# Output stage: a four-slot ring for the result tile, with result stores and style reloads moved from the sync queue to the scalar queue

A Trainium2 kernel in raw Bass, reviewed for correctness before it was run.

## The reference

~~~python
import numpy as np
import jax
import jax.numpy as jnp
def _softmax(x, axis=-1):
    return jax.nn.softmax(x, axis=axis)
def _gelu(x):
    return jax.nn.gelu(x, approximate=True)
def _silu(x):
    return jax.nn.silu(x)
def _sigmoid(x):
    return jax.nn.sigmoid(x)
def _layernorm(x, axis=-1, eps=1e-05):
    m = jnp.mean(x, axis=axis, keepdims=True)
    v = jnp.var(x, axis=axis, keepdims=True)
    return (x - m) / jnp.sqrt(v + eps)
def _scatter_add(tgt, idx, src, axis=0):
    return tgt.at[idx].add(src)
def _segment_sum(src, seg, n):
    return jax.ops.segment_sum(src, seg, n)
kernel_name = 'mk_cond_seq_d2_seqx_r2_78c132'
def setup_inputs(seed: int=0):
    np.random.seed(seed)
    _w = jnp.asarray
    def _rec_inputs():
        import jax
        import jax.numpy as jnp
        _rk = jax.random.key(seed)
        x = 7.22e-05 + 1 * jax.random.normal(jax.random.fold_in(_rk, 1), (4, 1024, 512), jnp.float32)
        _lenS = 1024 - jax.random.randint(jax.random.fold_in(_rk, 7), (4,), 0, max(1, 1024 // 4) + 1, jnp.int32)
        _lenS2 = 1024 - jax.random.randint(jax.random.fold_in(_rk, 8), (4,), 0, max(1, 1024 // 4) + 1, jnp.int32)
        cond_1024 = 0.0061147 + 1.02565 * jax.random.normal(jax.random.fold_in(_rk, 11), (4, 512), jnp.float32)
        return (x, cond_1024)
    x, cond_1024 = _rec_inputs()
    def _L0_cond_setup():
        import jax, jax.numpy as jnp
        import numpy as np
        DIM = 512
        FF_MULT = 2
        EPS = 1e-06
        def _ln(x):
            mu = jnp.mean(x, axis=-1, keepdims=True)
            var = jnp.mean(jnp.square(x - mu), axis=-1, keepdims=True)
            return (x - mu) * jax.lax.rsqrt(var + EPS)
        key = jax.random.key(seed)
        ks = jax.random.split(key, 12)
        b, n, d = (4, 1024, DIM)
        h = FF_MULT * d
        s = lambda fan_in: 1.0 / np.sqrt(fan_in)
        return {'x': jax.random.normal(ks[0], (b, n, d), jnp.float32), 't': jax.random.normal(ks[1], (b, d), jnp.float32), 'ada_w': jax.random.normal(ks[2], (d, 6 * d), jnp.float32) * s(d), 'ada_b': jnp.zeros((6 * d,), jnp.float32), 'ssm_w1': jax.random.normal(ks[3], (d, d), jnp.float32) * s(d), 'ssm_b1': jnp.zeros((d,), jnp.float32), 'ssm_w2': jax.random.normal(ks[4], (d, d), jnp.float32) * s(d), 'ssm_b2': jnp.zeros((d,), jnp.float32), 'ff_w1': jax.random.normal(ks[5], (d, h), jnp.float32) * s(d), 'ff_b1': jnp.zeros((h,), jnp.float32), 'ff_w2': jax.random.normal(ks[6], (h, d), jnp.float32) * s(h), 'ff_b2': jnp.zeros((d,), jnp.float32)}
    _L0_cond_all = _L0_cond_setup()
    _L0_cond_in = {k: v for k, v in _L0_cond_all.items() if k in ('ada_w', 'ada_b', 'ssm_w1', 'ssm_b1', 'ssm_w2', 'ssm_b2', 'ff_w1', 'ff_b1', 'ff_w2', 'ff_b2')}
    del _L0_cond_all
    def _L1_cond_setup():
        import jax, jax.numpy as jnp
        import numpy as np
        EPS = 1e-05
        def _sln(h, w, ln_g, ln_b, Wg, bg, Wb, bb):
            mu = jnp.mean(h, axis=-1, keepdims=True)
            var = jnp.mean((h - mu) ** 2, axis=-1, keepdims=True)
            ln = (h - mu) / jnp.sqrt(var + EPS) * ln_g + ln_b
            gamma = (w @ Wg.T + bg)[:, None, :]
            beta = (w @ Wb.T + bb)[:, None, :]
            return gamma * ln + beta
        key = jax.random.key(seed)
        ks = jax.random.split(key, 20)
        B, N, D = (4, 512, 512)
        F = 4 * D
        s = lambda fan: 1.0 / np.sqrt(fan)
        inp = {'hidden': jax.random.normal(ks[0], (B, N, D), jnp.float32), 'w': jax.random.normal(ks[1], (B, D), jnp.float32), 'ln_g': jnp.ones((D,), jnp.float32), 'ln_b': jnp.zeros((D,), jnp.float32), 'Wg': jax.random.normal(ks[2], (D, D), jnp.float32) * s(D), 'bg': jnp.zeros((D,), jnp.float32), 'Wb': jax.random.normal(ks[3], (D, D), jnp.float32) * s(D), 'bb': jnp.zeros((D,), jnp.float32), 'Wqkv': jax.random.normal(ks[4], (3 * D, D), jnp.float32) * s(D), 'bqkv': jnp.zeros((3 * D,), jnp.float32), 'Wp': jax.random.normal(ks[5], (D, D), jnp.float32) * s(D), 'bp': jnp.zeros((D,), jnp.float32), 'W1': jax.random.normal(ks[6], (F, D), jnp.float32) * s(D), 'b1': jnp.zeros((F,), jnp.float32), 'W2': jax.random.normal(ks[7], (D, F), jnp.float32) * s(F), 'b2': jnp.zeros((D,), jnp.float32), 'num_heads': 16}
        return inp
    _L1_cond_all = _L1_cond_setup()
    _L1_cond_in = {k: v for k, v in _L1_cond_all.items() if k in ('ln_g', 'ln_b', 'Wg', 'bg', 'Wb', 'bb', 'Wqkv', 'bqkv', 'Wp', 'bp', 'W1', 'b1', 'W2', 'b2')}
    del _L1_cond_all
    return {'x': x, 'cond_1024': cond_1024, 'L0_cond_ada_w': _L0_cond_in['ada_w'], 'L0_cond_ada_b': _L0_cond_in['ada_b'], 'L0_cond_ssm_w1': _L0_cond_in['ssm_w1'], 'L0_cond_ssm_b1': _L0_cond_in['ssm_b1'], 'L0_cond_ssm_w2': _L0_cond_in['ssm_w2'], 'L0_cond_ssm_b2': _L0_cond_in['ssm_b2'], 'L0_cond_ff_w1': _L0_cond_in['ff_w1'], 'L0_cond_ff_b1': _L0_cond_in['ff_b1'], 'L0_cond_ff_w2': _L0_cond_in['ff_w2'], 'L0_cond_ff_b2': _L0_cond_in['ff_b2'], 'L1_cond_ln_g': _L1_cond_in['ln_g'], 'L1_cond_ln_b': _L1_cond_in['ln_b'], 'L1_cond_Wg': _L1_cond_in['Wg'], 'L1_cond_bg': _L1_cond_in['bg'], 'L1_cond_Wb': _L1_cond_in['Wb'], 'L1_cond_bb': _L1_cond_in['bb'], 'L1_cond_Wqkv': _L1_cond_in['Wqkv'], 'L1_cond_bqkv': _L1_cond_in['bqkv'], 'L1_cond_Wp': _L1_cond_in['Wp'], 'L1_cond_bp': _L1_cond_in['bp'], 'L1_cond_W1': _L1_cond_in['W1'], 'L1_cond_b1': _L1_cond_in['b1'], 'L1_cond_W2': _L1_cond_in['W2'], 'L1_cond_b2': _L1_cond_in['b2']}
def reference(x, cond_1024, L0_cond_ada_w, L0_cond_ada_b, L0_cond_ssm_w1, L0_cond_ssm_b1, L0_cond_ssm_w2, L0_cond_ssm_b2, L0_cond_ff_w1, L0_cond_ff_b1, L0_cond_ff_w2, L0_cond_ff_b2, L1_cond_ln_g, L1_cond_ln_b, L1_cond_Wg, L1_cond_bg, L1_cond_Wb, L1_cond_bb, L1_cond_Wqkv, L1_cond_bqkv, L1_cond_Wp, L1_cond_bp, L1_cond_W1, L1_cond_b1, L1_cond_W2, L1_cond_b2):
    import jax
    import jax.numpy as jnp
    def _L0_cond_ref(x, t, ada_w, ada_b, ssm_w1, ssm_b1, ssm_w2, ssm_b2, ff_w1, ff_b1, ff_w2, ff_b2):
        import jax, jax.numpy as jnp
        import numpy as np
        DIM = 512
        FF_MULT = 2
        EPS = 1e-06
        def _ln(x):
            mu = jnp.mean(x, axis=-1, keepdims=True)
            var = jnp.mean(jnp.square(x - mu), axis=-1, keepdims=True)
            return (x - mu) * jax.lax.rsqrt(var + EPS)
        emb = jnp.dot(jax.nn.silu(t), ada_w) + ada_b
        shift_msa, scale_msa, gate_msa, shift_mlp, scale_mlp, gate_mlp = jnp.split(emb, 6, axis=-1)
        norm = _ln(x) * (1.0 + scale_msa[:, None]) + shift_msa[:, None]
        h = jax.nn.gelu(jnp.dot(norm, ssm_w1) + ssm_b1, approximate=False)
        ssm_out = jnp.dot(h, ssm_w2) + ssm_b2
        x = x + gate_msa[:, None] * ssm_out
        norm2 = _ln(x) * (1.0 + scale_mlp[:, None]) + shift_mlp[:, None]
        hf = jax.nn.gelu(jnp.dot(norm2, ff_w1) + ff_b1, approximate=True)
        ff_out = jnp.dot(hf, ff_w2) + ff_b2
        x = x + gate_mlp[:, None] * ff_out
        return x
    def _L1_cond_ref(hidden, w, ln_g, ln_b, Wg, bg, Wb, bb, Wqkv, bqkv, Wp, bp, W1, b1, W2, b2, num_heads):
        import jax, jax.numpy as jnp
        import numpy as np
        EPS = 1e-05
        def _sln(h, w, ln_g, ln_b, Wg, bg, Wb, bb):
            mu = jnp.mean(h, axis=-1, keepdims=True)
            var = jnp.mean((h - mu) ** 2, axis=-1, keepdims=True)
            ln = (h - mu) / jnp.sqrt(var + EPS) * ln_g + ln_b
            gamma = (w @ Wg.T + bg)[:, None, :]
            beta = (w @ Wb.T + bb)[:, None, :]
            return gamma * ln + beta
        B, N, D = hidden.shape
        hd = D // num_heads
        h = _sln(hidden, w, ln_g, ln_b, Wg, bg, Wb, bb)
        qkv = (h @ Wqkv.T + bqkv).reshape(B, N, num_heads, hd, 3)
        q = jnp.moveaxis(qkv[..., 0], 2, 1)
        k = jnp.moveaxis(qkv[..., 1], 2, 1)
        v = jnp.moveaxis(qkv[..., 2], 2, 1)
        energy = jnp.einsum('bhqd,bhkd->bhqk', q, k)
        att = jax.nn.softmax(energy, axis=-1) / D ** 0.5
        out = jnp.einsum('bhqk,bhkd->bhqd', att, v)
        out = jnp.moveaxis(out, 1, 2).reshape(B, N, D)
        out = out @ Wp.T + bp
        h1 = out + hidden
        h2 = _sln(h1, w, ln_g, ln_b, Wg, bg, Wb, bb)
        return h2 + h1
    x = _L0_cond_ref(x, cond_1024, L0_cond_ada_w, L0_cond_ada_b, L0_cond_ssm_w1, L0_cond_ssm_b1, L0_cond_ssm_w2, L0_cond_ssm_b2, L0_cond_ff_w1, L0_cond_ff_b1, L0_cond_ff_w2, L0_cond_ff_b2)
    x = _L1_cond_ref(x, cond_1024, L1_cond_ln_g, L1_cond_ln_b, L1_cond_Wg, L1_cond_bg, L1_cond_Wb, L1_cond_bb, L1_cond_Wqkv, L1_cond_bqkv, L1_cond_Wp, L1_cond_bp, L1_cond_W1, L1_cond_b1, L1_cond_W2, L1_cond_b2, 16)
    return x
_drawn_inputs = setup_inputs
def setup_inputs(seed=0):
    import zlib
    import numpy as np
    out = dict(_drawn_inputs(seed))
    spreads = {'L0_cond_ada_b': (0.0, 0.1),
     'L0_cond_ssm_b1': (0.0, 0.1),
     'L0_cond_ssm_b2': (0.0, 0.1),
     'L0_cond_ff_b1': (0.0, 0.1),
     'L0_cond_ff_b2': (0.0, 0.1),
     'L1_cond_ln_g': (1.0, 0.2),
     'L1_cond_ln_b': (0.0, 0.1),
     'L1_cond_bg': (0.0, 0.1),
     'L1_cond_bb': (0.0, 0.1),
     'L1_cond_bqkv': (0.0, 0.8),
     'L1_cond_bp': (0.0, 0.1),
     'L1_cond_b1': (0.0, 0.1),
     'L1_cond_b2': (0.0, 0.1)}
    factors = {}
    for name, (base, spread) in spreads.items():
        noise = np.random.default_rng([zlib.crc32(name.encode()), seed]).standard_normal(out[name].shape)
        drawn = base * np.exp(spread * noise) if base else spread * noise
        out[name] = jnp.asarray(drawn.astype(out[name].dtype))
    for name, factor in factors.items():
        out[name] = (out[name] * factor).astype(out[name].dtype)
    return out
~~~

## The kernel before

This version passed the check below.

Parts that the change does not touch are left out, as marked.

~~~python
from contextlib import ExitStack
import concourse.bass as bass
from concourse import mybir
P = 128
B, N, D = 4, 1024, 512
T = B * N
FF = 2 * D
H, HD = 16, 32
KT = D // P
FT = FF // P
CH = 512
NCH = T // CH
TT = CH // P
G = B * KT
HG = P // HD
KC = N // P
QH = N // CH
RING = 3
STACK_LOADS = 9
A_RING = 4
L0_EPS, L1_EPS = 1e-6, 1e-5
F32 = mybir.dt.float32
F32R = mybir.dt.float32r
ALU = mybir.AluOpType
ACT = mybir.ActivationFunctionType
AX = mybir.AxisListType
SHIFT_MSA, SCALE_MSA, GATE_MSA, SHIFT_MLP, SCALE_MLP, GATE_MLP, GAMMA, BETA, SLN_S, SLN_T, BIAS_MSA, BIAS_MLP = range(12)
ROW_ORDER = (GAMMA, BETA, SHIFT_MSA, SCALE_MSA, SHIFT_MLP, SCALE_MLP, GATE_MSA, GATE_MLP)
TURNED = (SCALE_MSA, SHIFT_MSA, SCALE_MLP, SHIFT_MLP, SLN_S, SLN_T)
SPREAD = (GATE_MLP, GATE_MSA, SLN_S, SLN_T, BIAS_MLP, BIAS_MSA)
SPREAD_ORDER = (SLN_S, SLN_T, GATE_MSA, BIAS_MSA, GATE_MLP, BIAS_MLP)
C_B1, C_FB1, C_BQ, C_BK = 0, KT, KT + FT, KT + FT + KT
NCOL = KT + FT + 2 * KT
R_B2, R_FB2, R_BV, R_BP = range(4)
HI, LO = 0, 1
TERMS = ((HI, HI), (HI, LO), (LO, HI))
# ... lines 37 to 48 left out
def early(nc, *specs):
    with ExitStack() as ctx:
        return [ctx.enter_context(nc.sbuf_tensor(*spec)) for spec in specs]
# ... lines 52 to 59 left out
def load_attended(eng, sh, s):
    for k in range(KT):
        eng.dma_start(sh.projection_a[s % A_RING][:, k].bitcast(F32),
                      sh.at_d[KT * (s // QH) + k, s % QH]).then_inc(sh.a_loaded[s % A_RING], 16)
def load_residual(eng, sh, s):
    eng.dma_start(sh.projection_x[s % A_RING], sh.x2_d[s * CH:(s + 1) * CH].rearrange("(t p) d -> p t d", p=P)).then_inc(sh.x_loaded[s % A_RING], 16)
def load_style(eng, sh, b):
    for i in range(2):
        eng.dma_start(sh.style[:, b % 2, i], sh.rows_d[2 + i, b].partition_broadcast(P)).then_inc(sh.st_loaded[b % 2], 16)
def project_chunk(pe, sh, s):
    a = sh.projection_a[s % A_RING]
    pe.wait_ge(sh.a_loaded[s % A_RING], 16 * KT * (s // A_RING + 1))
    for t in range(TT):
        acc = sh.ps[4 * (s % 2) + t]
# ... lines 74 to 83 left out
def setup_stage(nc, sh, x_in, cond_t, ada_w, wg_t, wb_t, row_bias, lngb, colpack, neg_mask, ident_in, weights):
    with ExitStack() as ctx:
        def sb(name, shape, dt=F32):
            return ctx.enter_context(nc.sbuf_tensor(name, shape, dt))
        def sem(name):
            return ctx.enter_context(nc.semaphore(name))
        SLOTS = 4
# ... lines 91 to 98 left out
        stats = sb("su_stats", [P, TT, 6])
        mv = sb("su_mv", [P, TT, 2])
        ve = sb("su_ve", [P, TT])
        rstd = sb("su_rstd", [P, TT])
        cond_loaded = sem("su_cond_loaded")
        consts_loaded = sem("su_consts_loaded")
# ... lines 105 to 122 left out
        def raw_view(n):
            return raw_weight(sh, weights, n)
        block = ctx.enter_context(nc.Block())
        @block.sync
        def _(sp):
            for n in range(8):
                if n >= SLOTS:
                    sp.wait_ge(row_ps_ready, n - SLOTS + 1)
                row = ROW_ORDER[n]
                src = ada_w[:, row * D:(row + 1) * D] if row < 6 else (wg_t if row == GAMMA else wb_t)
                sp.dma_start(mod_w[:, n % SLOTS], src.rearrange("(k p) n -> p k n", p=P)).then_inc(mod_w_loaded[n % SLOTS], 16)
                if n in (4, 5):
                    sp.dma_start(raw_view(n - 4), weights[n - 4]).then_inc(raw_loaded[n - 4], 16)
        @block.scalar
        def _(act):
            act.dma_start(cond[:], cond_t).then_inc(cond_loaded, 16)
# ... lines 139 to 148 left out
            for n in range(2):
                act.wait_ge(raw_loaded[n], 16)
                nc.scalar.copy(sh.w0[:, HI, n, :], sh.w0_raw[:, LO, n, :]).then_inc(w_hi, 1)
        @block.tensor
        def _(pe):
            def turn_rows():
# ... lines 155 to 163 left out
            for n, row in enumerate(ROW_ORDER):
# ... lines 165 to 168 left out
                pe.wait_ge(mod_w_loaded[n % SLOTS], 16 * (n // SLOTS + 1))
                act_t = silu if row < 6 else cond
                for k in range(KT):
                    last = pe.matmul(ps[n][0:B, :], act_t[:, k, :], mod_w[:, n % SLOTS, k, :], start=k == 0, stop=k == KT - 1)
                last.then_inc(row_ps_ready, 1)
        @block.vector
        def _(dve):
            nc.vector.memset(sh.ones2[:].bitcast(F32), 0.0).then_inc(br_step, 1)
# ... lines 177 to 186 left out
            for t in range(TT):
                dve.wait_ge(stats_ready, t + 1)
                nc.vector.bn_aggr(mv[:, t, :], stats[:, t, :]).then_inc(mv_ready, 1)
            dve.wait_ge(rstd_ready, 1)
            for t in range(TT):
                nc.vector.tensor_scalar(sh.xn1[:, t, :], sh.xa[:, t, :], mv[:, t, 0:1], rstd[:, t:t + 1],
                                        ALU.subtract, ALU.mult).then_inc(xn_ready, 1)
            for n, row in enumerate(ROW_ORDER):
# ... lines 195 to 198 left out
                dve.wait_ge(row_ps_ready, n + 1)
                one = 1.0 if row in (SCALE_MSA, SCALE_MLP) else 0.0
                nc.vector.scalar_tensor_tensor(rows[:, row, :], ps[n][0:B, :], one, rows[:, row, :], ALU.add, ALU.add).then_inc(rows_ready, 1)
                if row in (GATE_MSA, GATE_MLP):
                    bias = BIAS_MSA if row == GATE_MSA else BIAS_MLP
                    dve.wait_ge(rows_ready, n + 1)
                    nc.vector.tensor_tensor(rows[:, bias, :], rows[:, bias, :], rows[:, row, :], ALU.mult).then_inc(bias_gated, 1)
# ... lines 206 to 212 left out
            nc.vector.tensor_copy(sh.mod[:].rearrange("p a k b -> p (a k b)"), ps[0][:, 0:len(TURNED) * KT * B]).then_inc(mod_ready, 1)
        @block.gpsimd
        def _(pool):
            nc.gpsimd.memset(sh.minus_half[:], -0.5)
# ... lines 217 to 219 left out
            pool.wait_ge(ve_ready, 1)
            nc.gpsimd.tensor_tensor(ve[:], mv[:, :, 1], sh.eps[:, 0], ALU.add).then_inc(ve_ready, 1)
            pool.wait_ge(ve_ready, 2)
            nc.gpsimd.tensor_tensor(rstd[:], ve[:], sh.minus_half[:], ALU.pow).then_inc(rstd_ready, 1)
            pool.wait_ge(gb_step, 3)
            for row in SPREAD_ORDER:
                if row in ROW_ORDER:
                    pool.wait_ge(rows_ready, ROW_ORDER.index(row) + 1)
                elif row in (BIAS_MSA, BIAS_MLP):
                    pool.wait_ge(bias_gated, 1 if row == BIAS_MSA else 2)
                pool.dma_start(sh.rows_d[SPREAD.index(row)], rows[:, row, :]).then_inc(rows_stored, 16)
            pool.wait_ge(rows_stored, 16 * len(SPREAD))
# ... lines 232 to 234 left out
def l0_stage(nc, sh, x_in, weights, wqkv):
    with ExitStack() as ctx:
        def sb(name, shape, dt=F32):
            return ctx.enter_context(nc.sbuf_tensor(name, shape, dt))
        def sem(name):
            return ctx.enter_context(nc.semaphore(name))
# ... lines 241 to 249 left out
        stats = sb("l0_stats", [P, 2, TT, 6])
        mv = sb("l0_mv", [P, 2, TT, 2])
        ve = sb("l0_ve", [P, 2, TT])
        rstd = sb("l0_rstd", [P, 2, TT])
        x_loaded = sem("l0_x_loaded")
        gate_loaded = [sem("l0_gate_msa_loaded"), sem("l0_gate_mlp_loaded")]
# ... lines 256 to 287 left out
        PER = 4 + KT + KT + FT
        U_L1, U_T2, U_T1, U_F1 = 0, 4, 8, 12
        def uses(s, at):
            return at - U_T1 if s is None else KT + PER * s + at
        def before(s):
            return None if isinstance(s, int) and s == 0 else s - 1
        def banks(parity, flip):
            lo = 4 * ((parity + flip) % 2)
            return ps[lo:lo + 4]
        block = ctx.enter_context(nc.Block())
        @block.sync
        def _(sp):
            def load_x(s):
# ... lines 301 to 304 left out
            def step(s, parity, b_next, first, last):
# ... lines 306 to 310 left out
                if not first:
                    store(s - 1, 1 - parity)
                    if parity == 0 and not last:
                        load_gate(1, b_next)
            def store(s, slot):
                if isinstance(s, int) and s == NCH - 1:
                    for t in range(TT):
# ... lines 318 to 340 left out
            load_qkv(2)
            store(NCH - 1, 1)
            sp.wait_ge(first_x2_loaded, 16)
            sp.wait_ge(x1_free, 16 * (NCH - 1 + TT + 2))
        @block.tensor
        def _(pe):
            def turn(which, s, half):
# ... lines 348 to 379 left out
            def step(s, parity, first, last):
# ... lines 381 to 391 left out
                if first:
                    turn_ln2()
                else:
                    second_ff(before(s), a, between=turn_ln2)
                if first:
# ... lines 397 to 423 left out
            second_ff(NCH - 1, banks(0, 0), U_F1 - KT)
        @block.scalar
        def _(act):
            def slot_free(u):
                return [] if isinstance(u, int) and u < 2 else [(gt_hi, u - 1), (gt_lo, u - 1)]
            def affine(which, s, prev, b, half):
                for k in range(KT):
# ... lines 431 to 441 left out
            def step(s, parity, b, b_next, last):
# ... lines 443 to 449 left out
                if not last:
                    affine(0, s + 1, (s, U_T1), b_next, lo)
                gelu(ACT.Gelu_apprx_tanh, f1_done, s, U_F1 - (KT if last else 0), range(FT), C_FB1, hi + lo)
            affine(0, 0, (None, U_T1), 0, banks(0, 1))
            step(0, 0, 0, 0, False)
# ... lines 455 to 459 left out
            for c in range(3):
                act.wait_ge(qkv_loaded[c], 16)
                nc.scalar.copy(sh.w0[:, HI, c, :], sh.w0_raw[:, LO, c, :]).then_inc(qkv_hi, 1)
        @block.vector
        def _(dve):
            def hi_parts(u0, n, dst):
# ... lines 466 to 468 left out
            def ln_stats(which, s, src):
# ... lines 470 to 472 left out
                for t in range(TT):
                    wait_apart(dve, sh.dve_passed, [(stats_ready[which], TT * s + t + 1)])
                    nc.vector.bn_aggr(mv[:, which, t, :], stats[:, which, t, :]).then_inc(mv_ready[which], 1)
            def ln_apply(which, s, src, dst=None):
                dst = xn[which] if dst is None else dst
                dve.wait_ge(rstd_ready[which], s + which)
                for t in range(TT):
                    if which == 1 and not (isinstance(s, int) and s == 0):
                        dve.wait_ge(turned[which], TT * (s - 1) + t + 1)
                    nc.vector.tensor_scalar(dst[:, t, :], src[:, t, :], mv[:, which, t, 0:1], rstd[:, which, t:t + 1],
                                            ALU.subtract, ALU.mult).then_inc(xn_ready[which], 1)
            def residual(which, s, half, src, dst, done, ready):
# ... lines 485 to 493 left out
            def step(s, parity, b, b_prev, first, last):
# ... lines 495 to 515 left out
                if not last:
                    hi_parts(uses(s, U_T1), KT, nt)
                hi_parts(uses(s, U_F1 - (KT if last else 0)), FT, hf)
            nc.vector.memset(ve[:], 0.0).then_inc(x1_free, 32)
            hi_parts(uses(None, U_T1), KT, nt)
# ... lines 521 to 531 left out
            second_residual(NCH - 1, 1, banks(0, 0), B - 1)
        @block.gpsimd
        def _(pool):
            def lo_parts(u0, n, dst):
# ... lines 536 to 539 left out
            def inv_std(which, s, eps=0):
                s = s - (1 - which)
                pool.wait_ge(mv_ready[which], TT * (s + 1))
                nc.gpsimd.tensor_tensor(ve[:, which, :], mv[:, which, :, 1], sh.eps[:, eps], ALU.add).then_inc(ve_ready[which], 1)
                pool.wait_ge(ve_ready[which], s + 1)
                nc.gpsimd.tensor_tensor(rstd[:, which, :], ve[:, which, :], sh.minus_half[:], ALU.pow).then_inc(rstd_ready[which], 1)
            def add_gated_bias(which, s, b, tokens):
                pool.wait_ge(bias_loaded[which], 16 * (b + 1))
# ... lines 548 to 556 left out
            def step(s, parity, b, b_prev, last):
# ... lines 558 to 560 left out
                if first:
                    split_ff2(4)
                else:
                    add_gated_bias(1, s - 1, b_prev, x1[:, 1 - parity])
                inv_std(1, s)
# ... lines 566 to 570 left out
                if first:
                    split_ff2(5)
                lo_parts(uses(s, U_F1 - (KT if last else 0)), FT, hf)
            lo_parts(uses(None, U_T1), KT, nt)
            step(0, 0, 0, None, False)
# ... lines 576 to 581 left out
def qkv_stage(nc, sh):
    with ExitStack() as ctx:
        def sb(name, shape, dt=F32):
            return ctx.enter_context(nc.sbuf_tensor(name, shape, dt))
        def sem(name):
            return ctx.enter_context(nc.semaphore(name))
        NM = 2 * KT
# ... lines 589 to 596 left out
        stats = sb("qk_stats", [P, TT, 6])
        mv = sb("qk_mv", [P, TT, 2])
        ve = sb("qk_ve", [P, TT])
        rstd = sb("qk_rstd", [P, TT])
        x_loaded = [sem("qk_x_loaded0"), sem("qk_x_loaded1")]
        stats_ready, mv_ready = sem("qk_stats_ready"), sem("qk_mv_ready")
# ... lines 603 to 613 left out
        x_v = sh.x2_d.rearrange("(s t p) d -> s p t d", s=NCH, p=P)
        block = ctx.enter_context(nc.Block())
        @block.sync
        def _(sp):
            def load_x(s, slot):
# ... lines 619 to 636 left out
            sp.wait_ge(sh.stack_loaded[RING - 1], 16 * STACK_LOADS)
        @block.tensor
        def _(pe):
            def turn(s, lo=0):
# ... lines 641 to 647 left out
            def step(s, parity, last):
                first = isinstance(s, int) and s == 0
                if first:
                    pe.wait_ge(gt_full, KT)
                for k in range(KT if first else 0):
                    pe.wait_ge(gt_hi, k + 1)
                    pe.wait_ge(gt_lo, k + 1)
# ... lines 655 to 660 left out
                pe.wait_ge(gt_lo, KT * (s + 1))
                for m in range(KT if first else 0, NM):
                    if m >= KT and not (isinstance(s, int) and s == 0):
                        pe.wait_ge(v_ready, TT * (s - 1) + m - KT + 1)
# ... lines 665 to 682 left out
            step(NCH - 1, 1, True)
        @block.scalar
        def _(act):
            def styled(s, b):
# ... lines 687 to 694 left out
            def step(s, b, b_next, half):
# ... lines 696 to 700 left out
                if b_next is not None:
                    styled(s + 1, b_next)
                def store(t):
                    act.wait_ge(v_ready, TT * s + t + 1)
                    dst = sh.v_d[bass.ds(KT * b, KT), :, half * TT + t, :]
                    act.dma_start(dst.rearrange("g p f -> p g f"),
                                  v[:, t, :].rearrange("p (g f) -> p g f", g=KT)).then_inc(v_free, 16)
                for t in range(TT):
                    store(t)
            act.dma_start(bv[:], sh.biasrows_in[R_BV].partition_broadcast(P)).then_inc(bv_loaded, 16)
            styled(0, 0)
# ... lines 712 to 716 left out
            act.wait_ge(v_free, 16 * TT * (NCH + 1))
        @block.vector
        def _(dve):
            def norm(s, slot, loads):
# ... lines 721 to 723 left out
                for t in range(TT):
                    wait_apart(dve, sh.dve_passed, [(stats_ready, TT * (s - 1) + t + 1)])
                    nc.vector.bn_aggr(mv[:, t, :], stats[:, t, :]).then_inc(mv_ready, 1)
                dve.wait_ge(rstd_ready, s)
                for t in range(TT):
                    dve.wait_ge(turned, TT * (s - 1) + t + 1)
                    nc.vector.tensor_scalar(xn[:, t, :], x[slot][:, t, :], mv[:, t, 0:1], rstd[:, t:t + 1],
                                            ALU.subtract, ALU.mult).then_inc(xn_ready, 1)
            def hi_parts(s, parity):
# ... lines 733 to 750 left out
            nc.vector.memset(ve[:], 0.0).then_inc(qk_free, 16 * NM)
            nc.vector.memset(rstd[:], 0.0).then_inc(v_free, 16 * TT)
            nc.vector.memset(mv[:], 0.0).then_inc(x_loaded[0], 16)
            nc.vector.memset(stats[:], 0.0).then_inc(xn_ready, TT)
            dve.wait_ge(x_loaded[0], 16)
# ... lines 756 to 762 left out
            step(NCH - 1, 1, None)
        @block.gpsimd
        def _(pool):
            def inv_std(s):
                pool.wait_ge(mv_ready, TT * s)
                nc.gpsimd.tensor_tensor(ve[:], mv[:, :, 1], sh.eps[:, 1], ALU.add).then_inc(ve_ready, 1)
                pool.wait_ge(ve_ready, s)
                nc.gpsimd.tensor_tensor(rstd[:], ve[:], sh.minus_half[:], ALU.pow).then_inc(rstd_ready, 1)
            def lo_parts(s, parity):
                for k in range(KT):
# ... lines 773 to 783 left out
def attention_stage(nc, sh, wp_t):
    with ExitStack() as ctx:
        def sb(name, shape, dt=F32):
            return ctx.enter_context(nc.sbuf_tensor(name, shape, dt))
        def sem(name):
            return ctx.enter_context(nc.semaphore(name))
        STEPS = QH * KC
        PAIRS = STEPS // 2
        UNITS = HG * TT
        LEAD = 13
        SWITCH = STEPS - LEAD
        TURN = (SWITCH + KC + 1, SWITCH + 1)
        PARTS = 2
        DC = CH // PARTS
        DEN_STEP = KC // 2 - 1
        ROWS = P // HG
        DW = CH // ROWS
# ... lines 801 to 840 left out
        SOFTMAX_SCALE = float(D) ** -0.5
        LOADS = 16 * (STACK_LOADS + 1)
# ... lines 843 to 852 left out
        def units_of_step(g, slot, i, with_next):
            if i >= SWITCH and not with_next:
                return []
            whose, at = (g + 1, (slot + 1) % RING) if i >= SWITCH else (g, slot)
            n = 2 * ((i - SWITCH) % STEPS)
            return [(whose, at, (n + a) // UNITS, (n + a) % UNITS, QH * UNITS * whose + n + a) for a in range(2)]
        FIRST_UNITS = 2 * LEAD
        block = ctx.enter_context(nc.Block())
        @block.sync
        def _(sp):
            def load_group(g, slot):
# ... lines 864 to 880 left out
            def widen_rden(g, half):
# ... lines 882 to 893 left out
                for j in range(HG):
                    sp.dma_start(rden[HD * j:HD * (j + 1), half],
                                 sh.rden_d[half, j].partition_broadcast(HD)).then_inc(rden_loaded[half], 16)
            def store(g, half):
                sp.wait_ge(out_ready, halves(g, half))
                sp.dma_start(sh.at_d[g, half], out[:, half].bitcast(F32)).then_inc(out_free[half], 16)
            def group(g, slot, nth=None, first=False, load=True, with_next=True):
                if not with_next:
# ... lines 902 to 907 left out
                    for b in range(2):
                        load_style(sp, sh, b)
                if not first and load:
                    sp.wait_ge(av_done, STEPS * g)
                    load_group(g + 2, (slot + 2) % RING)
                if not first:
                    store(g - 1, 0)
                    spread_den(g - 1, 1)
                place_neg(g, slot, 1)
                if not first:
                    widen_rden(g - 1, 1)
                    store(g - 1, 1)
                spread_den(g, 0)
                if with_next:
# ... lines 922 to 928 left out
            for half in range(QH):
                store(G - 1, half)
            for half in range(QH):
                sp.wait_ge(sh.a_loaded[half], 16 * KT)
                sp.wait_ge(sh.x_loaded[half], 16)
                sp.wait_ge(sh.st_loaded[half], 32)
        @block.tensor
        def _(pe):
            def max_unit(unit, keys):
# ... lines 938 to 977 left out
            def den_of_step(g, i, with_next):
# ... lines 979 to 982 left out
                elif i == KC + KC // 2 + 1:
                    den(g, PAIRS // 2, range(PARTS), halves(g + 1, 0) if with_next else None)
                elif i > KC // 2 and i != KC + KC // 2:
                    den(g, (i - KC // 2) // 2, [i % 2])
# ... lines 987 to 1035 left out
            project_chunk(pe, sh, 0)
        @block.scalar
        def _(act):
            def take_av(g, half):
# ... lines 1040 to 1069 left out
            take_den(G - 1, 1)
        @block.vector
        def _(dve):
            def take_max(g, slot, half, u, n):
# ... lines 1074 to 1117 left out
            dve.wait_ge(av_taken, halves(G - 1, 1))
            dve.wait_ge(out_ready, halves(G - 1, 1) - 2)
            dve.wait_ge(out_free[1], 16 * G)
            nc.vector.tensor_tensor(out[:, 1, HI], av_sb[:, 1], rden[:, 1], ALU.mult).then_inc(last_hi, 1)
            nc.vector.tensor_tensor(prod[:, 1], av_sb[:, 1], rden[:, 1], ALU.mult).then_inc(last_hi, 1)
            dve.wait_ge(last_hi, 2)
            dve.wait_ge(out_ready, halves(G - 1, 0))
            nc.vector.tensor_tensor(out[:, 1, LO], prod[:, 1], out[:, 1, HI].bitcast(F32), ALU.subtract).then_inc(out_ready, 1)
        @block.gpsimd
        def _(pool):
            def multiply(g, half):
                pool.wait_ge(av_taken, halves(g, half))
                pool.wait_ge(rden_loaded[half], 16 * HG * (g + 1))
                nc.gpsimd.tensor_tensor(prod[:, half], av_sb[:, half], rden[:, half], ALU.mult).then_inc(prod_ready, 1)
            def round_off(g, half):
                pool.wait_ge(out_free[half], 16 * (g + 1))
                nc.gpsimd.tensor_tensor(out[:, half, HI], av_sb[:, half], rden[:, half], ALU.mult).then_inc(out_hi, 1)
            def remain(g, half):
                pool.wait_ge(prod_ready, halves(g, half))
                pool.wait_ge(out_hi, halves(g, half))
                nc.gpsimd.tensor_tensor(out[:, half, LO], prod[:, half], out[:, half, HI].bitcast(F32), ALU.subtract).then_inc(out_ready, 1)
            def group(g, slot, nth=None, first=False, load=True, with_next=True):
                for pair in range(PAIRS if with_next else PAIRS - 1):
                    if not first:
                        if pair == 0:
                            round_off(g - 1, 0)
                        if pair == 1:
                            remain(g - 1, 0)
                        if pair == 3:
                            multiply(g - 1, 1)
                        if pair == 4:
                            round_off(g - 1, 1)
                        if pair == 5:
                            remain(g - 1, 1)
                    if pair == PAIRS - 1:
                        multiply(g, 0)
                    pool.wait_ge(exp_done, HG * (STEPS * g + 2 * pair + 2))
                    if not (first and pair < 2):
                        pool.wait_ge(den_done, PAIRS * g + pair - 1)
                    a = 2 * pair % 4
                    nc.gpsimd.tensor_tensor(psum2[:, pair % 2], probs[:, a], probs[:, a + 1], ALU.add).then_inc(pair_ready, 1)
            nc.gpsimd.memset(ks[96:98, 0:RING - 1].bitcast(F32), 1.0).then_inc(ones_ready, 1)
            pool.wait_ge(ones_ready, 1)
            pool.wait_ge(wp_split, 1)
            nc.gpsimd.tensor_tensor(sh.wp[:, LO], wp_raw[:], sh.wp[:, HI].bitcast(F32), ALU.subtract).then_inc(wp_lo, 1)
            pool.wait_ge(wp_lo, 1)
            groups(pool, group)
            multiply(G - 1, 0)
            round_off(G - 1, 0)
            remain(G - 1, 0)
PROJECTION_TILES = (("o_x01", [P, 2, TT, D], F32), ("o_a23", [P, 2, KT, 2, CH], F32R), ("o_a01", [P, 2, KT, 2, CH], F32R),
                    ("o_x23", [P, 2, TT, D], F32), ("o_style", [P, 2, 2, D], F32))
PROJECTION_WORDS = 2 * 2 * TT * D + 2 * 2 * KT * 2 * CH + 2 * 2 * D
def out_stage(nc, sh, y_out):
    with ExitStack() as ctx:
        def sb(name, shape, dt=F32):
            return ctx.enter_context(nc.sbuf_tensor(name, shape, dt))
        def sem(name):
            return ctx.enter_context(nc.semaphore(name))
        sb("o_tiles_place", [P, PROJECTION_WORDS])
        h1 = sb("o_h1", [P, 2, TT, D])
        h1t = sb("o_h1t", [P, TT, D])
        z = sb("o_z", [P, 2, TT, D])
        stats = sb("o_stats", [P, TT, 6])
        mv = sb("o_mv", [P, 2, TT, 2])
        ve = sb("o_ve", [P, TT])
        rstd = sb("o_rstd", [P, 2, TT])
        x_loaded, st_loaded = sh.x_loaded, sh.st_loaded
        p_done, h1_ready = sh.p_done, sh.h1_ready
        stats_ready, mv_ready = sem("o_stats_ready"), sem("o_mv_ready")
        ve_ready, rstd_ready = sem("o_ve_ready"), sem("o_rstd_ready")
        centred, h1t_ready, y_ready = sem("o_centred"), sem("o_h1t_ready"), sem("o_y_ready")
        z_free = [sem("o_z_free0"), sem("o_z_free1")]
        y_v = y_out.rearrange("(s t p) d -> s p t d", s=NCH, p=P)
        LAST = NCH - 1
        block = ctx.enter_context(nc.Block())
        @block.sync
        def _(sp):
            def load_chunk(s):
                if s >= A_RING:
                    sp.wait_ge(p_done, TT * (s - A_RING + 1))
                if s == LAST - 1:
                    for half in range(QH):
                        sp.wait_ge(sh.out_free[half], 16 * (G + 1))
                load_attended(sp, sh, s)
                if s >= A_RING:
                    sp.wait_ge(h1_ready, TT * (s - A_RING + 1))
                load_residual(sp, sh, s)
            def store(s):
                sp.wait_ge(y_ready, TT * (s + 1))
                sp.dma_start(y_v[s], z[:, s % 2]).then_inc(z_free[s % 2], 16)
            for s in range(2, A_RING):
                load_chunk(s)
            for s in range(LAST):
                if s + A_RING < NCH:
                    load_chunk(s + A_RING)
                if s >= 1:
                    store(s - 1)
                if s % 2 == 0 and 2 <= s < NCH - 2:
                    load_style(sp, sh, s // 2 + 1)
            store(LAST - 1)
            for t in range(TT):
                sp.wait_ge(y_ready, TT * LAST + t + 1)
                sp.dma_start(y_v[LAST][:, t], z[:, LAST % 2, t]).then_inc(z_free[LAST % 2], 16)
            sp.wait_ge(z_free[0], 16 * NCH // 2)
            sp.wait_ge(z_free[1], 16 * (NCH // 2 - 1 + TT))
        @block.tensor
        def _(pe):
            for s in range(1, NCH):
                project_chunk(pe, sh, s)
        @block.vector
        def _(dve):
            def add_residual(s, t):
                dve.wait_ge(p_done, TT * s + t + 1)
                nc.vector.tensor_tensor(h1[:, s % 2, t, :], sh.ps[4 * (s % 2) + t][:], sh.projection_x[s % A_RING][:, t, :], ALU.add).then_inc(h1_ready, 1)
                dve.wait_ge(h1_ready, TT * s + t + 1)
                nc.vector.bn_stats(stats[:, t, :], h1[:, s % 2, t, :]).then_inc(stats_ready, 1)
            def aggregate(s, t):
                dve.wait_ge(stats_ready, TT * s + t + 1)
                nc.vector.bn_aggr(mv[:, s % 2, t, :], stats[:, t, :]).then_inc(mv_ready, 1)
            def centre(s, t):
                dve.wait_ge(mv_ready, TT * s + t + 1)
                nc.vector.scalar_tensor_tensor(z[:, s % 2, t, :], h1[:, s % 2, t, :], mv[:, s % 2, t, 0:1],
                                               sh.style[:, s // 2 % 2, 0], ALU.subtract, ALU.mult).then_inc(centred, 1)
            def finish(s, t):
                dve.wait_ge(centred, TT * s + t + 1)
                dve.wait_ge(h1t_ready, TT * s + t + 1)
                nc.vector.scalar_tensor_tensor(z[:, s % 2, t, :], z[:, s % 2, t, :], rstd[:, s % 2, t:t + 1], h1t[:, t, :],
                                               ALU.mult, ALU.add).then_inc(y_ready, 1)
            def output_ready(s):
                dve.wait_ge(st_loaded[s // 2 % 2], 32 * (s // 4 + 1))
                if s >= 2:
                    dve.wait_ge(z_free[s % 2], 16 * (s // 2))
                dve.wait_ge(rstd_ready, s + 1)
            for s in range(NCH):
                dve.wait_ge(x_loaded[s % A_RING], 16 * (s // A_RING + 1))
                for t in range(TT):
                    add_residual(s, t)
                    if s == LAST and t == TT - 1:
                        aggregate(s, t)
                    if s >= 1:
                        if t == 0:
                            output_ready(s - 1)
                        centre(s - 1, t)
                    if s < LAST or t < TT - 1:
                        aggregate(s, t)
                    if s >= 1:
                        finish(s - 1, t)
            for t in range(TT):
                if t == 0:
                    dve.wait_ge(z_free[LAST % 2], 16 * (LAST // 2))
                centre(LAST, t)
            dve.wait_ge(rstd_ready, NCH)
            for t in range(TT):
                finish(LAST, t)
        @block.gpsimd
        def _(pool):
            def inv_std(s):
                pool.wait_ge(mv_ready, TT * (s + 1))
                nc.gpsimd.tensor_tensor(ve[:], mv[:, s % 2, :, 1], sh.eps[:, 1], ALU.add).then_inc(ve_ready, 1)
                pool.wait_ge(ve_ready, s + 1)
                nc.gpsimd.tensor_tensor(rstd[:, s % 2], ve[:], sh.minus_half[:], ALU.pow).then_inc(rstd_ready, 1)
            def add_shift(s, t, after):
                pool.wait_ge(h1_ready, TT * s + t + 1)
                if after > 0:
                    pool.wait_ge(y_ready, after)
                nc.gpsimd.tensor_tensor(h1t[:, t, :], h1[:, s % 2, t, :], sh.style[:, s // 2 % 2, 1], ALU.add).then_inc(h1t_ready, 1)
            for s in range(LAST):
                inv_std(s)
                pool.wait_ge(st_loaded[s // 2 % 2], 32 * (s // 4 + 1))
                for t in range(TT):
                    add_shift(s, t, TT * s + t if s < LAST - 1 else TT * (s - 1) + t + 1)
            for t in range(TT):
                if t == TT - 1:
                    inv_std(LAST)
                add_shift(LAST, t, TT * (LAST - 1) + t + 1)
def build(nc, x, cond_t, ada_w, wg_t, wb_t, row_bias, lngb, colpack, biasrows, neg_mask, ident, w1, w2, fw1, fw2, wqkv, wp_t, y,
          stages=5):
    with ExitStack() as ctx:
        sh = Shared()
        def sb(name, shape, dt=F32):
            return ctx.enter_context(nc.sbuf_tensor(name, shape, dt))
        sh.psum = ctx.enter_context(nc.psum_tensor("banks", [P, 8, CH], F32))
        sh.ps = [sh.psum[:, i] for i in range(8)]
        sh.ident = sb("ident_sb", [P, P])
        sh.cols = sb("cols", [P, NCOL])
        sh.mod = sb("mod", [P, len(TURNED), KT, B])
        sh.ones2 = sb("ones2", [P, P], F32R)
        sh.bias_rows = sb("bias_rows", [P, D], F32R)
        sh.minus_half = sb("minus_half", [P, TT])
        sh.eps = sb("eps", [P, 2, TT])
        sh.act_passed, sh.dve_passed, sh.pe_passed, sh.sp_passed = (ctx.enter_context(nc.semaphore(f"{e}_passed")) for e in ("act", "dve", "pe", "sp"))
        sh.biasrows_in = biasrows
        sh.rows_d = nc.dram_tensor("rows_scratch", [len(SPREAD), B, D], F32, kind="Internal").ap()
        sh.x2_d = nc.dram_tensor("x2_scratch", [T, D], F32, kind="Internal").ap()
        sh.qk_d = nc.dram_tensor("qk_scratch", [2, 2, G, P, N], F32, kind="Internal").ap()
        sh.v_d = nc.dram_tensor("v_scratch", [G, P, KC, P], F32, kind="Internal").ap()
        sh.rden_d = nc.dram_tensor("rden_scratch", [QH, HG, CH], F32, kind="Internal").ap()
        sh.at_d = nc.dram_tensor("attn_scratch", [G, QH, P, 2, CH], F32, kind="Internal").ap()
        weights = [w1.rearrange("(k p) n -> p k n", p=P), w2.rearrange("(k p) n -> p k n", p=P)]
        weights += [fw1[256 * i:256 * (i + 1)].rearrange("(k p) n -> p k n", p=P) for i in range(2)]
        weights += [fw2[512 * i:512 * (i + 1)].rearrange("(k p) n -> p k n", p=P) for i in range(2)]
        sh.stack_loaded = [ctx.enter_context(nc.semaphore(f"stack_loaded{i}")) for i in range(RING)]
        sh.a_loaded, sh.x_loaded, sh.st_loaded = ([ctx.enter_context(nc.semaphore(f"o_{n}_loaded{i}")) for i in range(size)]
                                                  for n, size in (("a", A_RING), ("x", A_RING), ("st", 2)))
        sh.out_free = [ctx.enter_context(nc.semaphore(f"at_out_free{i}")) for i in range(QH)]
        sh.p_done, sh.h1_ready = (ctx.enter_context(nc.semaphore("o_" + n)) for n in ("p_done", "h1_ready"))
        sh.early_qs, sh.early_ks = early(nc, ("early_qs", [P, RING, QH, HG, CH], F32R), ("early_ks", [P, RING, HG, N], F32R))
        with ExitStack() as l0:
            with nc.sbuf_tensor("l0_weights_raw", [P, 2, 6, 2048], F32) as raw:
                sh.w0_raw = raw
            sh.w0 = l0.enter_context(nc.sbuf_tensor("l0_weights", [P, 2, 6, 2048], F32R))
            sh.xa = l0.enter_context(nc.sbuf_tensor("chunk_in", [P, TT, D], F32))
            sh.xn2 = l0.enter_context(nc.sbuf_tensor("tokens_normed", [P, TT, D], F32))
            with ExitStack() as first:
                with nc.sbuf_tensor("l0_nt_raw", [P, 2, TT, D], F32) as raw:
                    sh.xn1 = raw[:, LO]
                sh.nt = first.enter_context(nc.sbuf_tensor("l0_nt", [P, 2, KT, CH], F32R))
# ... lines 1336 to 1340 left out
        sh.wp = ctx.enter_context(nc.sbuf_tensor("wp", [P, 2, KT, D], F32R, side="right"))
# ... lines 1342 to 1372 left out
def kernel(**inputs):
# ... lines 1374 to 1377 left out
    args = {k: nc.dram_tensor(k, v.shape, mybir.dt.from_np(v.dtype), kind="ExternalInput").ap() for k, v in arrays.items()}
    y = nc.dram_tensor("y", (T, D), F32, kind="ExternalOutput").ap()
# ... lines 1380 to 1383 left out
~~~

## The change

The last stage streams eight token chunks: projection, residual, normalisation, styled output. The change gives the result tile `z` four slots instead of two, so the vector engine need not wait so soon for a store to drain. Result stores and the later style loads are issued from the scalar engine, idle in this stage, so the sync engine only prefetches attended chunks and residuals. Per-slot semaphores and their waits are rescaled to the new ring depth.

~~~diff
--- before.py
+++ after.py
@@ -1164,8 +1164,9 @@
             groups(pool, group)
             multiply(G - 1, 0)
             round_off(G - 1, 0)
             remain(G - 1, 0)
+Z_RING = 4
 PROJECTION_TILES = (("o_x01", [P, 2, TT, D], F32), ("o_a23", [P, 2, KT, 2, CH], F32R), ("o_a01", [P, 2, KT, 2, CH], F32R),
                     ("o_x23", [P, 2, TT, D], F32), ("o_style", [P, 2, 2, D], F32))
 PROJECTION_WORDS = 2 * 2 * TT * D + 2 * 2 * KT * 2 * CH + 2 * 2 * D
 def out_stage(nc, sh, y_out):
@@ -1176,9 +1177,9 @@
             return ctx.enter_context(nc.semaphore(name))
         sb("o_tiles_place", [P, PROJECTION_WORDS])
         h1 = sb("o_h1", [P, 2, TT, D])
         h1t = sb("o_h1t", [P, TT, D])
-        z = sb("o_z", [P, 2, TT, D])
+        z = sb("o_z", [P, Z_RING, TT, D])
         stats = sb("o_stats", [P, TT, 6])
         mv = sb("o_mv", [P, 2, TT, 2])
         ve = sb("o_ve", [P, TT])
         rstd = sb("o_rstd", [P, 2, TT])
@@ -1186,9 +1187,9 @@
         p_done, h1_ready = sh.p_done, sh.h1_ready
         stats_ready, mv_ready = sem("o_stats_ready"), sem("o_mv_ready")
         ve_ready, rstd_ready = sem("o_ve_ready"), sem("o_rstd_ready")
         centred, h1t_ready, y_ready = sem("o_centred"), sem("o_h1t_ready"), sem("o_y_ready")
-        z_free = [sem("o_z_free0"), sem("o_z_free1")]
+        z_free = [sem(f"o_z_free{i}") for i in range(Z_RING)]
         y_v = y_out.rearrange("(s t p) d -> s p t d", s=NCH, p=P)
         LAST = NCH - 1
         block = ctx.enter_context(nc.Block())
         @block.sync
@@ -1202,26 +1203,24 @@
                 load_attended(sp, sh, s)
                 if s >= A_RING:
                     sp.wait_ge(h1_ready, TT * (s - A_RING + 1))
                 load_residual(sp, sh, s)
-            def store(s):
-                sp.wait_ge(y_ready, TT * (s + 1))
-                sp.dma_start(y_v[s], z[:, s % 2]).then_inc(z_free[s % 2], 16)
             for s in range(2, A_RING):
                 load_chunk(s)
+            for s in range(NCH - A_RING):
+                load_chunk(s + A_RING)
+        @block.scalar
+        def _(act):
             for s in range(LAST):
-                if s + A_RING < NCH:
-                    load_chunk(s + A_RING)
-                if s >= 1:
-                    store(s - 1)
-                if s % 2 == 0 and 2 <= s < NCH - 2:
-                    load_style(sp, sh, s // 2 + 1)
-            store(LAST - 1)
+                act.wait_ge(y_ready, TT * (s + 1))
+                act.dma_start(y_v[s], z[:, s % Z_RING]).then_inc(z_free[s % Z_RING], 16)
+                if s in (1, 3):
+                    load_style(act, sh, s // 2 + 2)
             for t in range(TT):
-                sp.wait_ge(y_ready, TT * LAST + t + 1)
-                sp.dma_start(y_v[LAST][:, t], z[:, LAST % 2, t]).then_inc(z_free[LAST % 2], 16)
-            sp.wait_ge(z_free[0], 16 * NCH // 2)
-            sp.wait_ge(z_free[1], 16 * (NCH // 2 - 1 + TT))
+                act.wait_ge(y_ready, TT * LAST + t + 1)
+                act.dma_start(y_v[LAST][:, t], z[:, LAST % Z_RING, t]).then_inc(z_free[LAST % Z_RING], 16)
+            for i in range(Z_RING):
+                act.wait_ge(z_free[i], 16 * (NCH // Z_RING + (TT - 1 if i == LAST % Z_RING else 0)))
         @block.tensor
         def _(pe):
             for s in range(1, NCH):
                 project_chunk(pe, sh, s)
@@ -1236,19 +1235,19 @@
                 dve.wait_ge(stats_ready, TT * s + t + 1)
                 nc.vector.bn_aggr(mv[:, s % 2, t, :], stats[:, t, :]).then_inc(mv_ready, 1)
             def centre(s, t):
                 dve.wait_ge(mv_ready, TT * s + t + 1)
-                nc.vector.scalar_tensor_tensor(z[:, s % 2, t, :], h1[:, s % 2, t, :], mv[:, s % 2, t, 0:1],
+                nc.vector.scalar_tensor_tensor(z[:, s % Z_RING, t, :], h1[:, s % 2, t, :], mv[:, s % 2, t, 0:1],
                                                sh.style[:, s // 2 % 2, 0], ALU.subtract, ALU.mult).then_inc(centred, 1)
             def finish(s, t):
                 dve.wait_ge(centred, TT * s + t + 1)
                 dve.wait_ge(h1t_ready, TT * s + t + 1)
-                nc.vector.scalar_tensor_tensor(z[:, s % 2, t, :], z[:, s % 2, t, :], rstd[:, s % 2, t:t + 1], h1t[:, t, :],
+                nc.vector.scalar_tensor_tensor(z[:, s % Z_RING, t, :], z[:, s % Z_RING, t, :], rstd[:, s % 2, t:t + 1], h1t[:, t, :],
                                                ALU.mult, ALU.add).then_inc(y_ready, 1)
             def output_ready(s):
                 dve.wait_ge(st_loaded[s // 2 % 2], 32 * (s // 4 + 1))
-                if s >= 2:
-                    dve.wait_ge(z_free[s % 2], 16 * (s // 2))
+                if s >= Z_RING:
+                    dve.wait_ge(z_free[s % Z_RING], 16 * (s // Z_RING))
                 dve.wait_ge(rstd_ready, s + 1)
             for s in range(NCH):
                 dve.wait_ge(x_loaded[s % A_RING], 16 * (s // A_RING + 1))
                 for t in range(TT):
@@ -1264,9 +1263,9 @@
                     if s >= 1:
                         finish(s - 1, t)
             for t in range(TT):
                 if t == 0:
-                    dve.wait_ge(z_free[LAST % 2], 16 * (LAST // 2))
+                    dve.wait_ge(z_free[LAST % Z_RING], 16 * (LAST // Z_RING))
                 centre(LAST, t)
             dve.wait_ge(rstd_ready, NCH)
             for t in range(TT):
                 finish(LAST, t)
~~~

## The check

The check is the build for the chip, then a run in the instruction-level simulator with its race detector on. The run must end, and the outputs must be finite and agree with the reference within bounds. The ways it can end:

A. it passes
B. a data race: two accesses to the same memory (SBUF, PSUM or DRAM) that nothing orders, a PSUM bank conflict among them
C. a semaphore race: a wait that different increments can meet, or an increment or clear that is not ordered with a wait and can change what the wait sees
D. deadlock or hang: instructions wait on each other for ever, whether the build finds the cycle, the simulator stops, or the run times out
E. NaN or inf turns up in an output or on the way
F. wrong values: finite, but they differ from the reference by more than the check allows
G. a read of memory that was never written or still holds another tile's data, or an access out of bounds
H. the build refuses the kernel: no space, an operand or instruction that the hardware rules do not allow, or a check of the builder such as low-precision accumulation
I. the chip stops the program with an error

## The review, before the run

Constants: `NCH` 8, `TT` 4, `A_RING` 4, `Z_RING` 4, `LAST` 7.

**`z` slots.** DVE writes them in `centre` and `finish`; ACT's DMA reads them. A store waits `act.wait_ge(y_ready, TT * (s + 1))`, so all four tiles are finished. Reuse starts at chunk 4. `output_ready(4..6)` waits for 16 on `z_free[0..2]`, which are the stores of chunks 0 to 2. Chunk 7 bypasses `output_ready` but waits `z_free[LAST % Z_RING], 16 * (LAST // Z_RING)`, which is `z_free[3] >= 16`, the store of chunk 3. Each wait stands before the first `centre` of its chunk.

**`z_free` totals.** Slots 0 to 2 get two stores each, 32. Slot 3 gets 16 from chunk 3 and 4 x 16 from chunk 7, 80. The last waits ask for 16 * 2 = 32 and 16 * (2 + 3) = 80. Chunk 7's stores start only after DVE has passed its wait for 16, so no later increment can meet that wait. The four tail DMAs share a semaphore but are awaited only at their full sum.

**Style.** `if s in (1, 3)` loads b = 2 and b = 3, as before. The b = 2 load overwrites slot 0 after `y_ready >= 8`. `finish` waits for both `centred` and `h1t_ready`, so the DVE and Pool reads of chunks 0 and 1 are over. The b = 3 load follows `y_ready >= 16`, which closes chunks 2 and 3. `st_loaded` goes from 32 to 64 per slot, and chunks 4 to 7 wait for 64. All waits for 32 come before the second pair of increments.

**Sync queue.** Without the stores, the loads still hold `p_done` for the attended slot (read by PE only) and `h1_ready` for the residual slot (read by `add_residual` only). Chunk 6 still waits for `out_free` before reading the last group's results. No load depended on SP's old `y_ready` waits.

**Other rings.** `h1`, `mv`, `rstd` and `h1t` keep their depth. Their reuse is ordered by `h1t_ready`, `mv_ready` and `y_ready`, not by the removed `z_free` waits.

**Deadlock.** ACT's stores and style loads wait only for `y_ready`. DVE waits for stores four chunks old. SP waits for `p_done` and `h1_ready`, which never need a later load. The style load for chunk 4 waits only for `y_ready` >= 8, the end of chunk 1. There is no cycle.

**Space.** In KiB per partition: `o_tiles_place` 104, `h1` 16, `h1t` 8, `z` 32, `wp` 16, about 4 of small and persistent tiles. That is about 180, under the roughly 208 usable that the Trainium skill's SBUF page gives. Two more semaphores are negligible.

**Operands and values.** HWDGE stores from ACT are already used in `qkv_stage`. Shapes, dtypes and arithmetic are unchanged. `centre` fills every slot before it is read.

**Least trusted place.** `z` now covers 16 KiB more, and `stats`, `mv`, `ve` and `rstd` move up by as much. The attention stage leaves its last `out` stores in flight: only `load_chunk(LAST - 1)` waits for `sh.out_free`. `z[:, 2]` is written during trip 3 and `stats` on trip 0. If attention's 8 KiB `out` covers the new place of `stats`, about 160 KiB above the stage base, this is an unordered write against a DMA read.

The attention allocations are not shown. `qs` and `ks` take 96 KiB, and the value ring should end near 108. If `probs` (32) and `psum2` (16) follow, they reach 156. With `av_sb`, `rden` and `prod` before it, `out` starts near 168, clear of the new end at about 160. That order is likely but not proven. Other attention accesses are taken to be closed by the block boundary, as they already had to be for the old layout.

Chances: A 78, B 14, C 2, D 2, E 0.5, F 1, G 1, H 1, I 0.5.

Forecast: A.

## The result

The version passed the check. It also gave the right result on a Trainium2 chip.

## An earlier try

An earlier version of this change failed with a data race:

~~~text
RaceCondition: Single-core race (core 0)
WRITE(o_style) without proper synchronization with prior op READ(o_style) which is DVE instruction #1380, but this WRITE is only synchronized with DVE instructions through #1378. The current op is SDMA packets on HWDGE queue of SP (qSPDynamicHW) engines 0,1,2,3,4,5,6,7,8,9,10,11,12,13,14,15 (#599 on engine 0).
Prior Instruction I-13627 : DVE TensorScalarPtr wait:S[o_mv_ready]>=4 out=[dt.float32@o_z_set+1536:[[8192, 128], [1, 512]]] in=[dt.float32@o_h1_set+1536:[[4096, 128], [1, 512]], dt.float32@o_mv_set+6:[[16, 128], [1, 1]], dt.float32@o_style_set:[[2048, 128], [1, 512]]] op0=AluOpType.subtract reverse0=False op1=AluOpType.mult reverse1=False apply_transpose=False is_tensor_scalar_addr=False is_scalar_tensor_tensor=True is_tensor_tensor_scan=False negate_second_output=False  update:S[o_centred]++1
Current Instruction I-13114 :  SP DMACopy out=[dt.float32@o_style_set:[[2048, 128], [1, 512]]] in=[dt.float32@rows_scratch_set+5120:[[0, 128], [1, 512]]] queue=qSPDynamicHW mode=Copy oob_is_err=True cce_op=AluOpType.bypass single_packet=False ant_dge_precooked=True  update:S[o_st_loaded0]+=16
~~~

From that version to this one:

~~~diff
--- before.py
+++ after.py
@@ -1202,25 +1202,25 @@
                         sp.wait_ge(sh.out_free[half], 16 * (G + 1))
                 load_attended(sp, sh, s)
                 if s >= A_RING:
                     sp.wait_ge(h1_ready, TT * (s - A_RING + 1))
                 load_residual(sp, sh, s)
             for s in range(2, A_RING):
                 load_chunk(s)
             for s in range(NCH - A_RING):
                 load_chunk(s + A_RING)
-                if s % 2 == 1:
-                    load_style(sp, sh, s // 2 + 2)
         @block.scalar
         def _(act):
             for s in range(LAST):
                 act.wait_ge(y_ready, TT * (s + 1))
                 act.dma_start(y_v[s], z[:, s % Z_RING]).then_inc(z_free[s % Z_RING], 16)
+                if s in (1, 3):
+                    load_style(act, sh, s // 2 + 2)
             for t in range(TT):
                 act.wait_ge(y_ready, TT * LAST + t + 1)
                 act.dma_start(y_v[LAST][:, t], z[:, LAST % Z_RING, t]).then_inc(z_free[LAST % Z_RING], 16)
             for i in range(Z_RING):
                 act.wait_ge(z_free[i], 16 * (NCH // Z_RING + (TT - 1 if i == LAST % Z_RING else 0)))
         @block.tensor
         def _(pe):
             for s in range(1, NCH):
                 project_chunk(pe, sh, s)
~~~

## Which parts matter

Each of these was run through the same check:

- the change without its part at lines 1190 to 1223 (from `z_free = [sem("o_z_free0"), sem("o_z_free1")]`) of the kernel before: was refused by the build ("IndexError: list index out of range /   line 1346, in build: out_stage(nc, sh, y) /   line 1229, in out_stage: @block.vector")
- the change without its part at lines 1249 to 1268 (from `if s >= 2:`) of the kernel before: deadlocked ("DeadlockException: Deadlock detected! / simulate(): machine quiescent with 41 timeline(s) still parked — deadlock: /   core 0 I-13145: parked on SemWait { wait: SyncWait { sync_type: semaphore, id: 246, ant_name: Some("o_y_ready"), wait_mode: sem_ge_imm, wait_value: Some(20), wait_reg: None }, receive_overhead_ns: 4 }")

## Why

**Style reload: the place an earlier try broke.** `sh.style` has two slots, and the load of b = 2 overwrites slot 0, which chunks 0 and 1 read. DVE reads it in `centre` through `sh.style[:, s // 2 % 2, 0]`, and Pool reads it in `add_shift` through `sh.style[:, s // 2 % 2, 1]`. In the kernel before, SP issued this load after `store(s - 1)` at s = 2, so SP had already waited for `y_ready` >= 8.

In the earlier try the stores had gone to ACT but the style loads stayed on SP, after `load_chunk(s + A_RING)`. For chunk 5 the last DVE-related wait is `sp.wait_ge(h1_ready, TT * (s - A_RING + 1))`, which is 8. The eighth increment comes from `add_residual(1, 3)`. Code order after it is that call's `bn_stats`, then `centre(0, 3)`.

The message agrees. The read is a subtract and multiply with `wait:S[o_mv_ready]>=4` and `o_h1_set+1536`, which is chunk 0, t = 3. It is DVE #1380, while the write is ordered only through #1378. The source `rows_scratch_set+5120` is (2 * 4 + 2) * 512, so i = 0 and b = 2. By the code, chunk 1's reads and the b = 3 load had the same hole; the message reports only the first case.

The step to this version changes only where the style loads are issued. They now follow `act.wait_ge(y_ready, TT * (s + 1))` with s = 1 and s = 3, so 8 and 16. `finish` cannot run before `dve.wait_ge(centred, TT * s + t + 1)` and `dve.wait_ge(h1t_ready, TT * s + t + 1)`, so `y_ready` covers both the DVE and the Pool reads.

**Reuse of `z`.** Chunk s + 4 reuses the slot of chunk s. `dve.wait_ge(z_free[s % Z_RING], 16 * (s // Z_RING))` asks for 16 for chunks 4 to 6, and the wait before `centre(LAST, t)` asks for 16 on slot 3. Those are the stores of chunks 0 to 3.

The run that kept the old waits shows the slip. With four semaphores, `z_free[s % 2], 16 * (s // 2)` at s = 4 asks for 32 on `z_free[0]`. In DVE's code this wait stands before `centre(4, 0)` and every `finish(4, t)`. In ACT's code the wait for `y_ready` >= 20 stands before chunk 4's store. `z_free[0]` holds 16 from chunk 0, and the second 16 comes only from chunk 4's store. So DVE waits for ACT's store and ACT waits for DVE's finish.

The message shows a wait for `o_y_ready` at 20. By count it is ACT's, because Pool would already be parked in `add_shift(4, 1)` at 17. The DVE side is read from the code.

**Number of semaphores.** Without the part from line 1190 the build fails with `IndexError: list index out of range`. By count, `z_free[2]` at s = 6 is the first index past a list of two.

**End of the stage.** Slots 0 to 2 total 32 and slot 3 totals 16 + 4 * 16 = 80, as the last ACT waits ask.

**What is not settled.** The attention stage's allocations are left out, so the place of its `out` relative to the larger `z` cannot be computed here. The detector reported nothing there in the passing run. A `z` index left at `s % 2` beside the new stores was not run. Whether the ring saves time was not run.

## On a chip

The result states that a Trainium2 chip gave the right values, so what stays open is speed and behaviour under other timings. The Trainium skill's DMA: Bandwidth & Descriptors page says DMAs issued from SP and ACT share the same 16 engines, so moving the stores adds no DMA bandwidth; any gain from loads that no longer stand behind the stores' waits on SP, or from fewer stalls on `z`, was not measured in anything shown.

## The review in hindsight

The forecast was right. The deciding step was: "`finish` waits for both `centred` and `h1t_ready`, so the DVE and Pool reads of chunks 0 and 1 are over." The earlier try lacked the `y_ready` wait that this step rests on: before the style load SP had waited for `p_done` and `h1_ready`. The recount of `z_free` was right as well, and the deadlock with the old waits confirms how exact it had to be.

Two weak spots are real. The clause "chunks 4 to 7 wait for 64" is not literal: DVE calls `output_ready` only up to chunk 6, and Pool's wait sits in `for s in range(LAST)`. Chunk 7 is safe because it shares a style slot with chunk 6, whose waits come earlier on both engines.

"No load depended on SP's old `y_ready` waits" holds for the attended and residual loads only. The style load did depend on them, through its place after `store(s - 1)`, and the review never says so.

The least trusted place, `z` against attention's `out`, was one that the printed code could not settle. The run reported no race there; the earlier try had failed at the style reload.

## What to carry to other kernels

When stores move from one queue to another, look at what stayed behind: a load may have been ordered only by the wait in front of the store that left. Check that the wait now in front of it covers the last read by every reader of the slot; here `h1_ready` stopped two DVE instructions short of the reported read, with chunk 1's reads later still, and `y_ready` covered both engines. When a ring grows, change the slot count, the list of semaphores, the modulus and the wait value together: one set left old was an index error at build, the other a deadlock.
